# A change to a kernel

A Trainium2 kernel in raw Bass. Each change is traced through the code before it is run; then its result is given, and at the end why.

## The inputs

From the reference program:

~~~python
kernel_name = 'mk_prb_d1_jaxref_r8_7519e2'
~~~

The reference program's inputs, by name, type and shape:

~~~text
L0_attn_x: float32 [4, 1024, 128]
L0_attn_rby: float32 [3]
L0_attn_Wq: float32 [128, 128]
L0_attn_bq: float32 [128]
L0_attn_Wk: float32 [128, 128]
L0_attn_bk: float32 [128]
L0_attn_Wv: float32 [128, 128]
L0_attn_bv: float32 [128]
L0_attn_Wo: float32 [128, 128]
L0_attn_bo: float32 [128]
L0_attn_ln_gamma: float32 [128]
L0_attn_ln_beta: float32 [128]
L0_ffn_gate_w: float32 [128, 8]
L0_ffn_gate_b: float32 [8]
L0_ffn_w1: float32 [8, 128, 512]
L0_ffn_b1: float32 [8, 512]
L0_ffn_w2: float32 [8, 512, 128]
L0_ffn_b2: float32 [8, 128]
~~~

## The kernel

This version passes the check below. Parts that the changes do not touch are left out, as marked.

~~~python
from contextlib import ExitStack
import concourse.bass as bass
from concourse import mybir
F32 = mybir.dt.float32
BF16 = mybir.dt.bfloat16
F32R = mybir.dt.float32r
ALU = mybir.AluOpType
ACT = mybir.ActivationFunctionType
AX_X = mybir.AxisListType.X
P = 128
B, S, D = 4, 1024, 128
H, DK = 16, 8
NT = S // P
E, F = 8, 512
FT = F // P
CH = 512
NC = S // CH
U = 4
NG = H // U
NU = B * NG
NW = NU * NC
PARTS = 3
PROD = PARTS * PARTS * DK
KR = 96
KR2 = KR + PARTS
RING = 4
HALF = 2 * S
ITEMS = 16
LEAD = 3
PI = 3.14159265358979
PI_DOWN = 3.1415925
TILES = E * FT
CHUNKS = B * NC
LAG = 2
PARTS_STORES = PARTS * NG * 16
TAIL_STEPS = 16
ORDER = "01P23TII"
TENSION = abs(1.0 - 1.0)
PHASE = 0.1
EPS_ADAPTIVE = 0.1 * 1.2246467991473532e-16
ROUND = 1.5 * 2.0 ** 23
TWO_PI_HI = 6.28125
TWO_PI_LO = 6.283185307179586 - 6.28125
class Chain:
    def __init__(self, eng, sem):
        self.eng, self.sem, self.n, self.base, self.outer = eng, sem, 0, 0, []
    def done(self, ins):
        ins.then_inc(self.sem, 1)
        self.n += 1
    def settle(self):
        self.eng.wait_ge(self.sem, self.base + self.n)
    def link(self, ins):
        self.done(ins)
        self.settle()
    def turn(self, i, per_turn):
        self.outer.append((self.base, self.n, per_turn))
        self.base = self.base + i * per_turn
    def end_turns(self, turns):
        self.base, start, per_turn = self.outer.pop()
        assert self.n - start == per_turn, (self.n - start, per_turn)
        self.n = start + turns * per_turn
def row(vec, n=P):
    return vec.partition_broadcast(n)
def build(nc, x, rby, wqT, bq, wkT, bk, wvT, bv, woT, bo, gamma, beta, gate_w, gate_b, w1, b1T, w2, b2T,
          ident_in, freq, pos, rank_in, out):
    with ExitStack() as whole:
        def sb(ctx, name, shape, dt=F32):
            return ctx.enter_context(nc.sbuf_tensor(name, shape, dt))
        def sem(name):
            return whole.enter_context(nc.semaphore(name))
        qk_parts = nc.dram_tensor("qk_parts", (2, NU, PARTS, DK, U, S), BF16, kind="Internal").ap()
        mask_rows = nc.dram_tensor("mask_rows", (B, E, S), BF16, kind="Internal").ap()
        xp_rows = nc.dram_tensor("xp_rows", (B, S, D), F32, kind="Internal").ap()
        attn_sums = nc.dram_tensor("attn_sums", (2, B, P, S), F32, kind="Internal").ap()
        bank = whole.enter_context(nc.psum_tensor("bank", [P, 8, CH], F32))
        X = sb(whole, "X", [P, B * NT, D])
        V = sb(whole, "V", [P, B * NT, D])
# ... lines 78 to 149 left out
        max_ready = sem("max_ready")
        max_turned = sem("max_turned")
        maxT_ready = sem("maxT_ready")
        maxT_parts = sem("maxT_parts")
# ... lines 154 to 157 left out
        av_done = sem("av_done")
        sums_out = sem("sums_out")
        sums_stored = sem("sums_stored")
# ... lines 161 to 175 left out
        def two_banks(i):
            return bank[:, i:i + 2, :].rearrange("p c s -> p (c s)")
        with ExitStack() as experts:
# ... lines 179 to 184 left out
            XTH = sb(experts, "XTH", [P, B * S], F32R)
            XTL = sb(experts, "XTL", [P, B * S], F32R)
            with ExitStack() as one:
# ... lines 188 to 215 left out
                def tiles(t, b):
                    return t[:, bass.ds(b * NT, NT), :]
                def spread(t):
                    return t.unsqueeze(2).to_broadcast([P, NT, E])
                ranks = order[:].unsqueeze(1).to_broadcast([P, NT, E])
                with nc.Block() as block:
                    @block.sync
                    def _(sp):
                        xv = x.rearrange("b (t p) d -> p (b t) d", p=P)
                        for b in range(B):
                            sp.dma_start(X[:, b * NT:(b + 1) * NT, :], xv[:, b * NT:(b + 1) * NT, :]).then_inc(x_in[b], 16)
                        for dst, src in ((ident[:], ident_in), (gw[:], gate_w), (wq[:], wqT), (wk[:], wkT), (wv[:], wvT)):
                            sp.dma_start(dst, src).then_inc(weights_in, 16)
                        for dst, src in ((B1[:], b1T), (B2[:], b2T), (wo[:], woT)):
                            sp.dma_start(dst, src).then_inc(late_in, 16)
                        def move(b, first=False):
                            if not first:
                                sp.wait_ge(low_ready, 2 * b)
                            pair = bass.ds(b * (E // B), E // B)
                            sp.dma_start(raw[:, 0], w1[pair].rearrange("e d f -> d e f")).then_inc(experts_in, 16)
                            for i in range(E // B):
                                sp.dma_start(raw[:, 1, i, :].rearrange("p (t d) -> p t d", d=D),
                                             w2[bass.ds(b * (E // B) + i, 1)].rearrange(
                                                 "o (t p) d -> p (o t) d", p=P)).then_inc(experts_in, 16)
                            sp.wait_ge(xp_ready, b + 1)
                            sp.dma_start(xp_rows[bass.ds(b, 1)].rearrange("o (t p) d -> p (o t) d", p=P),
                                         xs[:]).then_inc(xp_stored, 16)
                            sp.wait_ge(maskT_ready, b + 1)
                            sp.dma_start(mask_rows[bass.ds(b, 1)].rearrange("o e s -> (o e) s"),
                                         maskT[:]).then_inc(mask_stored, 16)
                            for m, ready, stored in ((0, q_parts, q_stored), (1, k_parts, k_stored)):
                                sp.wait_ge(ready, b + 1)
                                for n in range(PARTS):
                                    for g in range(NG):
                                        rows = slice(g * U * DK, (g + 1) * U * DK)
                                        sp.dma_start(qk_parts[m, bass.ds(b * NG + g, 1), n].rearrange(
                                            "o d u s -> u (o d) s"), parts[rows, m, n, :]).then_inc(stored, 16)
                        move(0, first=True)
                        with sp.Fori(1, B) as b:
                            move(b)
                        sp.wait_ge(late_in, 3 * 16)
                        sp.wait_ge(xp_stored, B * 16)
                        sp.wait_ge(mask_stored, B * 16)
                        sp.wait_ge(q_stored, B * PARTS_STORES)
                        sp.wait_ge(k_stored, B * PARTS_STORES)
                    @block.scalar
                    def _(act):
# ... lines 263 to 273 left out
                        nc.scalar.activation(std, var, ACT.Sqrt).then_inc(std_ready, 1)
                        def front(b, first=False):
                            if not first:
                                act.wait_ge(gate_ready, b)
                                act.wait_ge(xn_split, b)
                            act.wait_ge(xn_turned, b + 1)
                            nc.scalar.copy(xnT[:], two_banks(0)).then_inc(xnT_ready, 1)
                            nc.scalar.copy(XTH[:, bass.ds(b * S, S)], two_banks(0)).then_inc(xnT_ready, 1)
                            act.wait_ge(xp_turned, b + 1)
                            nc.scalar.copy(xpT[:], two_banks(2)).then_inc(xpT_ready, 1)
                            act.wait_ge(prob_in, b + 1)
                            nc.scalar.activation(gate[:, 2], gate[:, 1], ACT.Exp).then_inc(prob_exp, 1)
# ... lines 286 to 301 left out
                            act.wait_ge(q_rest, b + 1)
                            nc.scalar.copy(parts[:, 0, 1, :], q32[:]).then_inc(q_second, 1)
                            act.wait_ge(k_rest, b + 1)
                            nc.scalar.copy(parts[:, 1, 1, :], k32[:]).then_inc(k_second, 1)
                            if not first:
                                act.wait_ge(mask_stored, b * 16)
                            act.wait_ge(mask_turned, b + 1)
                            nc.scalar.copy(maskT[:], bank[0:E, 6:8, :].rearrange("p c s -> p (c s)")).then_inc(maskT_ready, 1)
                            if not first:
                                act.wait_ge(low_ready, 2 * b)
                            act.wait_ge(experts_in, b * (3 * 16) + 3 * 16)
                            pair = bass.ds(b * (E // B), E // B)
                            nc.scalar.copy(W1H[:, pair, :], raw[:, 0]).then_inc(high_ready, 1)
                            nc.scalar.copy(W2H[:, pair, :], raw[:, 1]).then_inc(high_ready, 1)
                        front(0, first=True)
                        with act.Fori(1, B) as b:
                            front(b)
                    @block.vector
                    def _(dve):
# ... lines 321 to 368 left out
                        ch.link(v.reciprocal(rstd, rstd))
                        def normalise(b, first=False):
                            if not first:
                                dve.wait_ge(xn_turned, b)
# ... lines 373 to 379 left out
                        GATE_STEPS = 16
                        def front(b, ahead=True):
                            dve.wait_ge(xnT_ready, 2 * b + 2)
                            v.tensor_tensor(XTL[:, bass.ds(b * S, S)], xnT[:], XTH[:, bass.ds(b * S, S)].bitcast(F32),
# ... lines 384 to 421 left out
                    @block.gpsimd
                    def _(pool):
                        tt = nc.gpsimd.tensor_tensor
                        def encode(b, first=False):
                            pool.wait_ge(xn_ready, b + 1)
                            if not first:
                                pool.wait_ge(xp_turned, b)
                                pool.wait_ge(xp_stored, b * 16)
                            tt(xs[:], xc[:], pe_[:], ALU.add).then_inc(xp_ready, 1)
                        def front(b, ahead=True):
                            pool.wait_ge(k_read, 2 * b + 2)
                            tt(k32[:], k32[:], parts[:, 1, 0, :], ALU.subtract).then_inc(k_rest, 1)
                            if ahead:
                                encode(b + 1)
                            pool.wait_ge(k_second, b + 1)
                            tt(parts[:, 1, 2, :], k32[:], parts[:, 1, 1, :], ALU.subtract).then_inc(k_parts, 1)
                            pool.wait_ge(high_ready, 2 * b + 2)
                            pair = bass.ds(b * (E // B), E // B)
                            tt(W1L[:, pair, :], raw[:, 0], W1H[:, pair, :].bitcast(F32),
                               ALU.subtract).then_inc(low_ready, 1)
                            tt(W2L[:, pair, :], raw[:, 1], W2H[:, pair, :].bitcast(F32),
                               ALU.subtract).then_inc(low_ready, 1)
                        pool.wait_ge(pe_ready, 1)
                        encode(0, first=True)
                        with pool.Fori(0, B - 1) as b:
                            front(b)
                        front(B - 1, ahead=False)
                    @block.tensor
                    def _(pe):
                        mm, turned = nc.tensor.matmul, nc.tensor.transpose
                        pe.wait_ge(weights_in, 5 * 16)
                        def front(b, first=False):
                            if not first:
                                pe.wait_ge(k_read, 2 * b)
                            pe.wait_ge(xn_ready, b + 1)
                            for t in range(NT):
                                last = turned(bank[:, t // 4, (t % 4) * P:(t % 4 + 1) * P], xc[:, t, :], ident[:])
                            last.then_inc(xn_turned, 1)
                            if not first:
                                pe.wait_ge(v_read, b)
                            pe.wait_ge(xp_ready, b + 1)
                            for t in range(NT):
                                last = turned(bank[:, 2 + t // 4, (t % 4) * P:(t % 4 + 1) * P], xs[:, t, :], ident[:])
                            last.then_inc(xp_turned, 1)
                            if not first:
                                pe.wait_ge(maskT_ready, b)
                            pe.wait_ge(xnT_ready, 2 * b + 2)
                            for t in range(NT):
                                last = mm(bank[:, 7, t * E:(t + 1) * E], xnT[:, t * P:(t + 1) * P], gw[:], start=True, stop=True)
                            last.then_inc(gate_ready, 1)
                            pe.wait_ge(xpT_ready, b + 1)
                            for c in range(NC):
                                last = mm(bank[:, 4 + c, :], wq[:], xpT[:, c * CH:(c + 1) * CH], start=True, stop=True)
                            last.then_inc(q_ready, 1)
                            for c in range(NC):
                                last = mm(bank[:, c, :], wk[:], xpT[:, c * CH:(c + 1) * CH], start=True, stop=True)
                            last.then_inc(k_ready, 1)
                            for t in range(NT):
                                last = mm(bank[:, 2 + t // 4, (t % 4) * P:(t % 4 + 1) * P], xpT[:, t * P:(t + 1) * P], wv[:],
                                          start=True, stop=True)
                            last.then_inc(v_ready, 1)
                            pe.wait_ge(mask_ready, b + 1)
                            for t in range(NT):
                                last = turned(bank[0:E, 6 + t // 4, (t % 4) * P:(t % 4 + 1) * P], mask[:, t, :], ident[:])
                            last.then_inc(mask_turned, 1)
                        front(0, first=True)
                        with pe.Fori(1, B) as b:
                            front(b)
            HIDDEN = (0, 1, 6, 7)
            CREDIT_SPLIT, CREDIT_USED, CREDIT_RELU, CREDIT_SUM, CREDIT_BASE = 2, 4, 8, 2, 1
            with ExitStack() as one:
                mask_all = sb(one, "mask_all", [P, 2, E, CH], BF16)
                hid = sb(one, "hid", [P, 2, CH])
                HH = sb(one, "HH", [P, FT, CH], F32R)
                HL = sb(one, "HL", [P, FT, CH], F32R)
                masked = sb(one, "masked", [P, 2, CH])
                acc = sb(one, "acc", [P, CH])
                with nc.Block() as block:
                    @block.sync
                    def _(sp):
                        def load_mask(c):
                            b, half = c >> 1, c & 1
                            if not isinstance(c, int):
                                b = b & (B - 1)
                                sp.compute_val(b)
                                sp.compute_val(half)
                                sp.wait_ge(mask_spread, c * 16)
                                sp.wait_ge(sum_read, (c - 1) * E + CREDIT_SUM)
                            elif c:
                                sp.wait_ge(mask_spread, c * 16)
                            sp.dma_start(mask_all[:, bass.ds(half, 1)].rearrange("p o e s -> p (o e) s"),
                                         mask_rows[bass.ds(b, 1), :, bass.ds(half * CH, CH)].rearrange(
                                             "o e s -> (o e) s").partition_broadcast(P)).then_inc(mask_spread, 16)
                        load_mask(0)
                        load_mask(1)
                        with sp.Fori(2, CHUNKS) as c:
                            load_mask(c)
                        sp.wait_ge(mask_spread, CHUNKS * 16)
                    @block.scalar
                    def _(act):
                        with act.Fori(0, CHUNKS) as c:
                            for j in range(TILES):
                                e, t, n = j // FT, j % FT, c * TILES + j
                                act.wait_ge(hid_ready, n + 1)
                                act.wait_ge(hid_split, n - 1 + CREDIT_SPLIT)
                                act.wait_ge(hid_used, n - 3 + CREDIT_USED)
                                nc.scalar.activation(hid[:, j % 2, :], bank[:, HIDDEN[t], :], ACT.Relu,
                                                     bias=B1[:, e, t:t + 1]).then_inc(hid_relu, 1)
                                nc.scalar.activation(HH[:, t, :], bank[:, HIDDEN[t], :], ACT.Relu,
                                                     bias=B1[:, e, t:t + 1]).then_inc(hid_relu, 1)
                    @block.vector
                    def _(dve):
                        v = nc.vector
                        v.memset(masked[:, 0, 0:1], 0.0).then_inc(hid_split, CREDIT_SPLIT)
                        v.memset(masked[:, 0, 1:2], 0.0).then_inc(hid_used, CREDIT_USED)
                        v.memset(masked[:, 0, 2:3], 0.0).then_inc(hid_relu, CREDIT_RELU)
                        v.memset(masked[:, 0, 3:4], 0.0).then_inc(sum_read, CREDIT_SUM)
                        v.memset(masked[:, 0, 4:5], 0.0).then_inc(base_ready, CREDIT_BASE)
                        def split(c, j):
                            n = c * TILES + j
                            dve.wait_ge(hid_relu, 2 * n + 2 + CREDIT_RELU)
                            v.tensor_tensor(HL[:, j % FT, :], hid[:, j % 2, :], HH[:, j % FT, :].bitcast(F32),
                                            ALU.subtract).then_inc(hid_split, 1)
                        def take(c, e, first=False):
                            n = c * E + e
                            dve.wait_ge(hid_used, n * FT + FT + CREDIT_USED)
                            if e == 0:
                                dve.wait_ge(mask_spread, c * 16 + 16)
                                if not first:
                                    dve.wait_ge(acc_turned, c)
                            dst = acc[:] if e == 0 else masked[:, e % 2, :]
                            v.scalar_tensor_tensor(dst, bank[:, 2 + e % 2, :], B2[:, e:e + 1],
                                                   mask_all[:, bass.ds(c & 1, 1), e, :].rearrange("p o s -> p (o s)"),
                                                   ALU.add, ALU.mult).then_inc(sum_read, 1)
                        def add(c, e):
                            dve.wait_ge(sum_read, c * E + e + 1 + CREDIT_SUM)
                            if e > 1:
                                dve.wait_ge(acc_ready, c * (E - 1) + e - 1)
                            v.tensor_tensor(acc[:], acc[:], masked[:, e % 2, :], ALU.add).then_inc(acc_ready, 1)
                        def give(c):
                            dve.wait_ge(acc_turned, c + 1)
                            xt = X[:, bass.ds(c * (NT // NC), NT // NC), :]
                            v.tensor_tensor(xt, xt, bank[:, 5, :].rearrange("p (t d) -> p t d", d=D),
                                            ALU.add).then_inc(base_ready, 1)
                        def chunk(c, first=False):
                            for j in range(TILES):
                                e = j // FT
                                split(c, j)
                                if j % FT == 2 and e:
                                    take(c, e - 1, first)
                                if j % FT == 3 and e > 1:
                                    add(c, e - 1)
                                if not first and j == 2:
                                    take(c - 1, E - 1)
                                if not first and j == 3:
                                    add(c - 1, E - 1)
                                if not first and j == 7:
                                    give(c - 1)
                        dve.wait_ge(beta_added, B)
                        chunk(0, first=True)
                        with dve.Fori(1, CHUNKS) as c:
                            chunk(c)
                        take(CHUNKS - 1, E - 1)
                        add(CHUNKS - 1, E - 1)
                        give(CHUNKS - 1)
                    @block.gpsimd
                    def _(pool):
                        for b in range(B):
                            xt = X[:, b * NT:(b + 1) * NT, :]
                            nc.gpsimd.tensor_tensor(xt, xt, beta_row[:].unsqueeze(1).to_broadcast([P, NT, D]),
                                                    ALU.add).then_inc(beta_added, 1)
                    @block.tensor
                    def _(pe):
                        mm, turned = nc.tensor.matmul, nc.tensor.transpose
                        def first_weights(c, j):
                            e, t, n = j // FT, j % FT, c * TILES + j
                            pe.wait_ge(hid_relu, 2 * (n - 3) + CREDIT_RELU)
                            dst, cols, at = bank[:, HIDDEN[t], :], slice(t * P, (t + 1) * P), bass.ds(c * CH, CH)
                            mm(dst, W1H[:, e, cols], XTH[:, at], start=True, stop=False)
                            mm(dst, W1H[:, e, cols], XTL[:, at], start=False, stop=False)
                            mm(dst, W1L[:, e, cols], XTH[:, at], start=False, stop=True).then_inc(hid_ready, 1)
                        def second_weights(c, j):
                            e, t = j // FT, j % FT
                            if t == 0:
                                pe.wait_ge(sum_read, c * E + e - 1 + CREDIT_SUM)
                            pe.wait_ge(hid_split, c * TILES + j + 1 + CREDIT_SPLIT)
                            dst, cols = bank[:, 2 + e % 2, :], slice(t * P, (t + 1) * P)
                            mm(dst, W2H[:, e, cols], HH[:, t, :], start=(t == 0), stop=False)
                            mm(dst, W2H[:, e, cols], HL[:, t, :], start=False, stop=False)
                            last = mm(dst, W2L[:, e, cols], HH[:, t, :], start=False, stop=(t == FT - 1))
                            last.then_inc(hid_used, 1)
                        def turn(c):
                            pe.wait_ge(acc_ready, c * (E - 1) + E - 1)
                            pe.wait_ge(base_ready, c + CREDIT_BASE)
                            for t in range(NT // NC):
                                last = turned(bank[:, 5, t * P:(t + 1) * P], acc[:, t * P:(t + 1) * P], ident[:])
                            last.then_inc(acc_turned, 1)
                        def chunk(c, first=False):
                            for j in range(TILES):
                                first_weights(c, j)
                                if j >= LAG:
                                    second_weights(c, j - LAG)
                                elif not first:
                                    second_weights(c - 1, TILES + j - LAG)
                                if j == 5 and not first:
                                    turn(c - 1)
                        chunk(0, first=True)
                        with pe.Fori(1, CHUNKS) as c:
                            chunk(c)
                        second_weights(CHUNKS - 1, TILES - 2)
                        second_weights(CHUNKS - 1, TILES - 1)
                        turn(CHUNKS - 1)
        STEPS = NT
        WIDE = (4, 5, 0, 1)
        CREDIT_AV, CREDIT_EXP, CREDIT_ITEM, CREDIT_PAIR = STEPS, 2, 2, 1
        CREDIT_MAX, CREDIT_SUMS = PARTS * 16, 2 * U * 16
        UC = U * S
        LOADS = 2 * PARTS
        CREDIT_UNIT = LOADS * 16
        with ExitStack() as two:
            QS = sb(two, "QS", [KR2, RING * UC], BF16)
            KS = sb(two, "KS", [KR2, RING * UC], BF16)
            probs = sb(two, "probs", [P, 2, U, CH])
            VS = sb(two, "VS", [P, STEPS, U, 32])
            row_max = sb(two, "row_max", [P, ITEMS])
            neg_max = sb(two, "neg_max", [P, ITEMS])
            maxT = sb(two, "maxT", [ITEMS, P])
            zeros = sb(two, "zeros", [ITEMS, P])
            max_rest = sb(two, "max_rest", [ITEMS, P])
            max_parts = sb(two, "max_parts", [ITEMS, PARTS, P], BF16)
            sums = sb(two, "sums", [P, 2, CH])
            blank = sb(two, "blank", [KR - PROD, S], BF16)
            one_row = sb(two, "one_row", [PARTS, S], BF16)
            with nc.Block() as block:
                @block.sync
                def _(sp):
                    def ahead(*values):
                        for value in values:
                            if not isinstance(value, int):
                                sp.compute_val(value)
                    def load_unit(u):
                        slot = u & (RING - 1)
                        ahead(slot)
                        cols = bass.ds(slot * UC, UC)
                        sp.wait_ge(unit_in, u * (LOADS * 16) + CREDIT_UNIT)
                        for i in range(PARTS):
                            rows = slice(i * PARTS * DK, (i + 1) * PARTS * DK)
                            sp.dma_start(KS[rows, cols], qk_parts[1, bass.ds(u, 1)].rearrange(
                                "o n d u s -> (o n d) (u s)")).then_inc(unit_in, 16)
                            q = qk_parts[0, bass.ds(u, 1), i].rearrange("o d u s -> (o d) (u s)")
                            sp.dma_start(QS[rows, cols], q.unsqueeze(0).to_broadcast([PARTS, DK, UC])).then_inc(unit_in, 16)
                    def load_max(v):
                        slot = v & (2 * RING - 1)
                        ahead(slot)
                        sp.wait_ge(maxT_parts, v + 2)
                        sp.wait_ge(max_in, v * (PARTS * 16) + CREDIT_MAX)
                        for n in range(PARTS):
                            sp.dma_start(QS[KR + n:KR + n + 1, bass.ds(slot * HALF, HALF)],
                                         max_parts[:, n, :]).then_inc(max_in, 16)
                    def store_sums(w):
                        b, g, c = (w >> 3) & (B - 1), (w >> 1) & (NG - 1), w & (NC - 1)
                        ahead(b, g, c)
                        sp.wait_ge(sums_out, w + 1 + CREDIT_PAIR)
                        sp.wait_ge(sums_stored, w * (U * 16) + CREDIT_SUMS)
                        for u in range(U):
                            dst = attn_sums[:, bass.ds(b, 1), bass.ds(g * (U * DK) + u * DK, DK), bass.ds(c * CH, CH)]
                            sp.dma_start(dst.rearrange("m o d q -> (m o) d q"),
                                         sums[32 * u:32 * u + 2 * DK, bass.ds(c, 1), :]).then_inc(sums_stored, 16)
                    with sp.Fori(0, RING) as u:
                        load_unit(u)
                    with sp.Fori(0, LEAD) as v:
                        load_max(v)
                    load_max(LEAD)
                    with sp.Fori(0, NU - RING) as u:
                        store_sums(2 * u)
                        load_max(2 * u + (LEAD + 1))
                        store_sums(2 * u + 1)
                        ahead((u + RING) & (RING - 1))
                        sp.wait_ge(av_done, u * (NC * STEPS) + (NC * STEPS + CREDIT_AV))
                        load_unit(u + RING)
                        load_max(2 * u + (LEAD + 2))
                    with sp.Fori(2 * (NU - RING), NW - LEAD - 1) as w:
                        store_sums(w)
                        load_max(w + (LEAD + 1))
                    with sp.Fori(NW - LEAD - 1, NW) as w:
                        store_sums(w)
                    sp.wait_ge(sums_stored, NW * (U * 16) + CREDIT_SUMS)
                @block.tensor
                def _(pe):
                    mm = nc.tensor.matmul
                    def max_item(i, v):
                        if i == 0:
                            pe.wait_ge(unit_in, (v >> 1) * (LOADS * 16) + (LOADS * 16 + CREDIT_UNIT))
                        pe.wait_ge(item_read, v * ITEMS + (i - 1 + CREDIT_ITEM))
                        head, tile = i // NT, i % NT
                        at = (v & 7) * HALF + head * S
                        for c in range(NC):
                            last = mm(bank[:, 2 * (i % 2) + c, :], QS[0:KR, bass.ds(at + tile * P, P)],
                                      KS[0:KR, bass.ds(at + c * CH, CH)], start=True, stop=True)
                        last.then_inc(item_ready, 1)
                    def turn_max(v):
                        pe.wait_ge(max_ready, v + 1)
                        nc.tensor.transpose(bank[0:ITEMS, 7, 0:P], neg_max[:], ident[:]).then_inc(max_turned, 1)
                    def logits(w, t, u, wide=False, after_narrow=False):
                        if t == 0 and u == 0:
                            pe.wait_ge(max_in, (w >> 1) * (2 * PARTS * 16) + (2 * PARTS * 16 + CREDIT_MAX))
                        back = U if wide and not (after_narrow and t == 0) else 2
                        pe.wait_ge(exp_out, w * (STEPS * U) + (t * U + u + 1 - back + CREDIT_EXP))
                        at = ((w >> 1) & (RING - 1)) * UC + u * S
                        mm(bank[:, WIDE[u] if wide else 4 + u % 2, :], KS[:, bass.ds(at + t * P, P)],
                           QS[:, bass.ds(at + (w & 1) * CH, CH)], start=True, stop=True).then_inc(logits_ready, 1)
                    def product(w, t):
                        if t == 0:
                            pe.wait_ge(sums_out, w + CREDIT_PAIR)
                        pe.wait_ge(v_staged, (w >> 1) * STEPS + (t + 1))
                        pe.wait_ge(exp_out, w * (STEPS * U) + (t * U + U + CREDIT_EXP))
                        for u in range(U):
                            last = mm(bank[32 * u:32 * u + 32, 6, :], VS[:, t, u, :], probs[:, t % 2, u, :],
                                      start=(t == 0), stop=(t == STEPS - 1))
                        last.then_inc(av_done, 1)
                    def pair(w, items=True, turn=True, before=True):
                        wide = dict(wide=not items, after_narrow=turn)
                        if not items and turn:
                            pe.wait_ge(item_read, NW * ITEMS + CREDIT_ITEM)
                        for t in range(STEPS):
                            k = 0
                            for what in (ORDER if items else "01P2T3"):
                                if what in "0123":
                                    logits(w, t, int(what), **wide)
                                elif what == "I":
                                    max_item(2 * t + k, w + LEAD)
                                    k += 1
                                elif what == "P" and t:
                                    product(w, t - 1)
                                elif what == "P" and before:
                                    product(w - 1, STEPS - 1)
                                elif what == "T" and turn and t == 1:
                                    turn_max(w + (LEAD - 1))
                            if "T" not in ORDER and turn and t == 2:
                                turn_max(w + (LEAD - 1))
                    pe.wait_ge(pads_first, 2 * 16)
                    for i in range(ITEMS):
                        max_item(i, 0)
                    pe.wait_ge(pads_rest, 3 * 16)
                    with pe.Fori(1, LEAD) as v:
                        for i in range(ITEMS):
                            max_item(i, v)
                            if i == 3:
                                turn_max(v - 1)
                    pair(0, before=False)
                    with pe.Fori(1, NW - LEAD) as w:
                        pair(w)
                    pair(NW - LEAD, items=False)
                    with pe.Fori(NW - LEAD + 1, NW) as w:
                        pair(w, items=False, turn=False)
                    product(NW - 1, STEPS - 1)
                @block.scalar
                def _(act):
                    def pad(dst, src, signal):
                        rows, times = src.shape[0], dst.shape[1] // S
                        act.dma_start(dst.rearrange("p (n s) -> p n s", s=S),
                                      src[:].unsqueeze(1).to_broadcast([rows, times, S])).then_inc(signal, 16)
                    act.wait_ge(blank_ready, 2)
                    for operand in (KS, QS):
                        pad(operand[PROD:KR, 0:UC], blank, pads_first)
                    for operand in (KS, QS):
                        pad(operand[PROD:KR, UC:RING * UC], blank, pads_rest)
                    pad(KS[KR:KR2, :], one_row, pads_rest)
                    def exponentials(w, wide):
                        for t in range(STEPS):
                            act.wait_ge(av_done, w * STEPS + (t - 1 + CREDIT_AV))
                            for u in range(U):
                                act.wait_ge(logits_ready, w * (STEPS * U) + (t * U + u + 1))
                                nc.scalar.activation(probs[:, t % 2, u, :], bank[:, WIDE[u] if wide else 4 + u % 2, :],
                                                     ACT.Exp).then_inc(exp_out, 1)
                    with act.Fori(0, NW - LEAD) as w:
                        exponentials(w, wide=False)
                    with act.Fori(NW - LEAD, NW) as w:
                        exponentials(w, wide=True)
                @block.vector
                def _(dve):
                    v_ = nc.vector
                    v_.memset(blank[:], 0.0).then_inc(blank_ready, 1)
                    v_.memset(one_row[:], 1.0).then_inc(blank_ready, 1)
                    v_.memset(row_max[:, 0:1], 0.0).then_inc(item_read, CREDIT_ITEM)
                    v_.memset(row_max[:, 1:2], 0.0).then_inc(exp_out, CREDIT_EXP)
                    v_.memset(row_max[:, 2:3], 0.0).then_inc(av_done, CREDIT_AV)
                    v_.memset(row_max[:, 3:4], 0.0).then_inc(sums_stored, CREDIT_SUMS)
                    v_.memset(row_max[:, 4:5], 0.0).then_inc(max_in, CREDIT_MAX)
                    v_.memset(row_max[:, 7:8], 0.0).then_inc(unit_in, CREDIT_UNIT)
                    v_.memset(row_max[:, 5:6], 0.0).then_inc(sums_out, CREDIT_PAIR)
                    v_.memset(row_max[:, 6:7], 0.0).then_inc(maxT_parts, 1)
                    def reduce_item(i, v):
                        dve.wait_ge(item_ready, v * ITEMS + (i + 1))
                        v_.tensor_reduce(row_max[:, i:i + 1], two_banks(2 * (i % 2)), AX_X,
                                         ALU.max).then_inc(item_read, 1)
                    def negate(v):
                        dve.wait_ge(item_read, v * ITEMS + (ITEMS + CREDIT_ITEM))
                        v_.tensor_scalar(neg_max[:], row_max[:], -1.0, None, ALU.mult).then_inc(max_ready, 1)
                        dve.wait_ge(max_ready, v + 1)
                    def take_turned(v):
                        dve.wait_ge(max_turned, v + 1)
                        dve.wait_ge(maxT_parts, v + 1)
                        v_.tensor_copy(maxT[:], bank[0:ITEMS, 7, 0:P]).then_inc(maxT_ready, 1)
                    def take_sums(w):
                        dve.wait_ge(av_done, w * STEPS + (STEPS + CREDIT_AV))
                        dve.wait_ge(sums_stored, w * (U * 16) + CREDIT_SUMS - U * 16)
                        v_.tensor_copy(sums[:, bass.ds(w & 1, 1), :].rearrange("p o q -> p (o q)"),
                                       bank[:, 6, :]).then_inc(sums_out, 1)
                    def pair(w, items=True, turn=True, before=True):
                        if before:
                            take_sums(w - 1)
                        for t in range(STEPS):
                            if items:
                                reduce_item(2 * t, w + LEAD)
                            if turn and t == 2:
                                take_turned(w + (LEAD - 1))
                            if items:
                                reduce_item(2 * t + 1, w + LEAD)
                        if items:
                            negate(w + LEAD)
                    for i in range(ITEMS):
                        reduce_item(i, 0)
                    negate(0)
                    with dve.Fori(1, LEAD) as v:
                        for i in range(ITEMS):
                            reduce_item(i, v)
                            if i == 4:
                                take_turned(v - 1)
                        negate(v)
                    pair(0, before=False)
                    with dve.Fori(1, NW - LEAD) as w:
                        pair(w)
                    pair(NW - LEAD, items=False)
                    with dve.Fori(NW - LEAD, NW) as w:
                        take_sums(w)
                @block.gpsimd
                def _(pool):
                    ch = Chain(pool, pool_chain)
                    def stage_v(u, t):
                        pool.wait_ge(av_done, u * (NC * STEPS) + (t + 1))
                        pool.wait_ge(ones_set, 1)
                        at = bass.ds(((u >> 2) & (B - 1)) * NT + t, 1)
                        nc.gpsimd.tensor_copy(VS[:, t, :, 0:DK],
                                              V[:, at, bass.ds((u & (NG - 1)) * (U * DK), U * DK)].rearrange(
                                                  "p o (u d) -> p (o u) d", d=DK)).then_inc(v_staged, 1)
                    def split_max(v):
                        pool.wait_ge(maxT_ready, v + 1)
                        pool.wait_ge(max_in, v * (PARTS * 16) + CREDIT_MAX)
                        pool.wait_ge(ones_set, 1)
                        ch.link(nc.gpsimd.tensor_tensor(max_parts[:, 0, :], maxT[:], zeros[:], ALU.add))
                        ch.link(nc.gpsimd.tensor_tensor(max_rest[:], maxT[:], max_parts[:, 0, :], ALU.subtract))
                        ch.link(nc.gpsimd.tensor_tensor(max_parts[:, 1, :], max_rest[:], zeros[:], ALU.add))
                        nc.gpsimd.tensor_tensor(max_parts[:, 2, :], max_rest[:], max_parts[:, 1, :],
                                                ALU.subtract).then_inc(maxT_parts, 1)
                    nc.gpsimd.memset(zeros[:], 0.0)
                    nc.gpsimd.memset(VS[:], 1.0).then_inc(ones_set, 1)
                    for t in range(STEPS):
                        stage_v(0, t)
                    split_max(0)
                    split_max(1)
                    with pool.Fori(0, NU - 1) as u:
                        ch.turn(u, 2 * 3)
                        split_max(2 * u + 2)
                        stage_v(u + 1, 0)
                        stage_v(u + 1, 1)
                        split_max(2 * u + 3)
                        for t in range(2, STEPS):
                            stage_v(u + 1, t)
                        ch.end_turns(NU - 1)
        with ExitStack() as three:
            numer = sb(three, "numer", [P, B, S])
            denom = sb(three, "denom", [P, B, S])
            XP = sb(three, "XP", [P, B * NT, D])
            outT = sb(three, "outT", [P, 2, S])
            y = sb(three, "y", [P, 2, NT, D])
            result = sb(three, "result", [P, 2, NT, D])
            bn2 = sb(three, "bn2", [P, NT, 6])
            mean_var2 = sb(three, "mean_var2", [P, NT, 2])
            v8, s8, r8, shift = (sb(three, n, [P, 2, NT]) for n in ("v8", "s8", "r8", "shift"))
            with nc.Block() as block:
                @block.sync
                def _(sp):
                    ov = out.rearrange("b (t p) d -> b p t d", p=P)
                    for b in range(B):
                        for m, dst in ((1, denom), (0, numer)):
                            sp.dma_start(dst[:, b, :], attn_sums[m, b]).then_inc(tail_in[b], 16)
                        sp.dma_start(XP[:, b * NT:(b + 1) * NT, :],
                                     xp_rows[b].rearrange("(t p) d -> p t d", p=P)).then_inc(tail_xp[b], 16)
                    for b in range(B):
                        sp.wait_ge(result_ready, b + 1)
                        sp.dma_start(ov[b], result[:, b % 2]).then_inc(result_out, 16)
                        sp.wait_ge(result_out, b * 16 + 16)
                @block.scalar
                def _(act):
                    for b in range(B):
                        act.wait_ge(row_var, b + 1)
                        nc.scalar.activation(s8[:, b % 2], v8[:, b % 2], ACT.Sqrt).then_inc(row_std, 1)
                        act.wait_ge(row_scale, b + 1)
                        for t in range(NT):
                            last = nc.scalar.activation(y[:, b % 2, t, :], y[:, b % 2, t, :], ACT.Identity,
                                                        bias=shift[:, b % 2, t:t + 1], scale=r8[:, b % 2, t:t + 1])
                        last.then_inc(row_norm, NT)
                @block.tensor
                def _(pe):
                    for b in range(B):
                        pe.wait_ge(outT_ready, b + 1)
                        if b >= 2:
                            pe.wait_ge(y_ready, b - 1)
                        for t in range(NT):
                            last = nc.tensor.matmul(bank[:, 2 * (b % 2) + t // 4, (t % 4) * P:(t % 4 + 1) * P],
                                                    outT[:, b % 2, t * P:(t + 1) * P], wo[:], start=True, stop=True)
                        last.then_inc(proj_ready, 1)
                @block.vector
                def _(dve):
                    v = nc.vector
                    ch = Chain(dve, tail_chain)
                    def divide(b):
                        dve.wait_ge(tail_in[b], 32)
                        if b >= 2:
                            dve.wait_ge(proj_ready, b - 1)
                        ch.link(v.reciprocal(denom[:, b, :], denom[:, b, :]))
                        v.scalar_tensor_tensor(outT[:, b % 2, :], numer[:, b, :], OUT_FACTOR, denom[:, b, :],
                                               ALU.mult, ALU.mult).then_inc(outT_ready, 1)
                    def statistics(b):
                        dve.wait_ge(proj_ready, b + 1)
                        dve.wait_ge(xpb_ready, b + 1)
                        if b >= 2:
                            dve.wait_ge(result_ready, b - 1)
                        h = b % 2
                        v.tensor_tensor(y[:, h], two_banks(2 * h).rearrange("p (t d) -> p t d", d=D),
                                        XP[:, b * NT:(b + 1) * NT, :], ALU.add).then_inc(y_ready, 1)
                        dve.wait_ge(y_ready, b + 1)
                        for t in range(NT):
                            ch.done(v.bn_stats(bn2[:, t, :], y[:, h, t, :]))
                        ch.settle()
                        for t in range(NT):
                            ch.done(v.bn_aggr(mean_var2[:, t, :], bn2[:, t, :]))
                        ch.settle()
                        v.tensor_scalar(v8[:, h], mean_var2[:, :, 1], LN_EPS, None, ALU.add).then_inc(row_var, 1)
                    def scale_rows(b):
                        h = b % 2
                        dve.wait_ge(row_std, b + 1)
                        ch.link(v.reciprocal(r8[:, h], s8[:, h]))
                        ch.link(v.tensor_tensor(r8[:, h], r8[:, h], v8[:, h], ALU.mult))
                        ch.link(v.tensor_tensor(r8[:, h], r8[:, h], s8[:, h], ALU.add))
                        ch.link(v.tensor_scalar(r8[:, h], r8[:, h], 0.5, None, ALU.mult))
                        ch.link(v.reciprocal(r8[:, h], r8[:, h]))
                        v.scalar_tensor_tensor(shift[:, h], mean_var2[:, :, 0], -1.0, r8[:, h], ALU.mult,
                                               ALU.mult).then_inc(row_scale, 1)
                        dve.wait_ge(row_scale, b + 1)
                    def gammas(b):
                        h = b % 2
                        dve.wait_ge(row_norm, (b + 1) * NT)
                        v.tensor_tensor(y[:, h], y[:, h], gam_row[:].unsqueeze(1).to_broadcast([P, NT, D]),
                                        ALU.mult).then_inc(gam_done, 1)
                    divide(0)
                    for b in range(B):
                        statistics(b)
                        if b + 1 < B:
                            divide(b + 1)
                        scale_rows(b)
                        if b:
                            gammas(b - 1)
                    gammas(B - 1)
                @block.gpsimd
                def _(pool):
                    tt = nc.gpsimd.tensor_tensor
                    def residual(b):
                        pool.wait_ge(tail_xp[b], 16)
                        xp = XP[:, b * NT:(b + 1) * NT, :]
                        tt(xp, xp, bo_row[:].unsqueeze(1).to_broadcast([P, NT, D]), ALU.add).then_inc(xpb_ready, 1)
                    residual(0)
                    residual(1)
                    for b in range(B):
                        if b + 2 < B:
                            residual(b + 2)
                        if b >= 2:
                            pool.wait_ge(result_out, (b - 1) * 16)
                        pool.wait_ge(gam_done, b + 1)
                        tt(result[:, b % 2], y[:, b % 2], X[:, b * NT:(b + 1) * NT, :], ALU.add).then_inc(result_ready, 1)
def kernel(**inputs):
# ... lines 1004 to 1006 left out
    def take(name):
        return np.asarray(inputs[name])
    nc = bacc.Bacc("TRN2", target_bir_lowering=False, num_devices=1)
    laid = {
        "x": take("L0_attn_x"), "rby": take("L0_attn_rby"),
# ... lines 1012 to 1025 left out
    for name, a in laid.items():
        arrays[f"in_{name}"] = np.ascontiguousarray(a)
        args.append(nc.dram_tensor(f"in_{name}", arrays[f"in_{name}"].shape, mybir.dt.from_np(a.dtype),
                                   kind="ExternalInput").ap())
    out = nc.dram_tensor("out_0", (B, S, D), F32, kind="ExternalOutput").ap()
# ... lines 1031 to 1033 left out
~~~

## The check

Each version is built for the chip and then run in the instruction-level simulator with its race detector on. The run must end, and the outputs must be finite and agree with the reference within bounds. A version can fail by a data race, a semaphore race, a deadlock, NaN or inf, wrong values, a read of memory that it has not written, or a refusal by the build. The simulator fills memory that was never written with NaN and refuses most reads of bytes that still belong to an earlier tile.

## Change 1, to the kernel above

~~~diff
--- before.py
+++ after.py
@@ -787,17 +787,35 @@
                     for operand in (KS, QS):
                         pad(operand[PROD:KR, UC:RING * UC], blank, pads_rest)
                     pad(KS[KR:KR2, :], one_row, pads_rest)
-                    def exponentials(w, wide):
+                    def take_turned(v):
+                        act.wait_ge(max_turned, v + 1)
+                        act.wait_ge(maxT_parts, v + 1)
+                        nc.scalar.copy(maxT[:], bank[0:ITEMS, 7, 0:P]).then_inc(maxT_ready, 1)
+                    def take_sums(w):
+                        act.wait_ge(av_done, w * STEPS + (STEPS + CREDIT_AV))
+                        act.wait_ge(sums_stored, w * (U * 16) + CREDIT_SUMS - U * 16)
+                        nc.scalar.copy(sums[:, bass.ds(w & 1, 1), :].rearrange("p o q -> p (o q)"),
+                                       bank[:, 6, :]).then_inc(sums_out, 1)
+                    def exponentials(w, wide=False, turn=True, before=True):
                         for t in range(STEPS):
                             act.wait_ge(av_done, w * STEPS + (t - 1 + CREDIT_AV))
                             for u in range(U):
                                 act.wait_ge(logits_ready, w * (STEPS * U) + (t * U + u + 1))
                                 nc.scalar.activation(probs[:, t % 2, u, :], bank[:, WIDE[u] if wide else 4 + u % 2, :],
                                                      ACT.Exp).then_inc(exp_out, 1)
-                    with act.Fori(0, NW - LEAD) as w:
-                        exponentials(w, wide=False)
-                    with act.Fori(NW - LEAD, NW) as w:
-                        exponentials(w, wide=True)
+                                if before and t == 0 and u == 1:
+                                    take_sums(w - 1)
+                                if turn and t == 2 and u == 1:
+                                    take_turned(w + (LEAD - 1))
+                    for v in range(LEAD - 1):
+                        take_turned(v)
+                    exponentials(0, before=False)
+                    with act.Fori(1, NW - LEAD) as w:
+                        exponentials(w)
+                    exponentials(NW - LEAD, wide=True)
+                    with act.Fori(NW - LEAD + 1, NW) as w:
+                        exponentials(w, wide=True, turn=False)
+                    take_sums(NW - 1)
                 @block.vector
                 def _(dve):
                     v_ = nc.vector
@@ -819,42 +837,10 @@
                         dve.wait_ge(item_read, v * ITEMS + (ITEMS + CREDIT_ITEM))
                         v_.tensor_scalar(neg_max[:], row_max[:], -1.0, None, ALU.mult).then_inc(max_ready, 1)
                         dve.wait_ge(max_ready, v + 1)
-                    def take_turned(v):
-                        dve.wait_ge(max_turned, v + 1)
-                        dve.wait_ge(maxT_parts, v + 1)
-                        v_.tensor_copy(maxT[:], bank[0:ITEMS, 7, 0:P]).then_inc(maxT_ready, 1)
-                    def take_sums(w):
-                        dve.wait_ge(av_done, w * STEPS + (STEPS + CREDIT_AV))
-                        dve.wait_ge(sums_stored, w * (U * 16) + CREDIT_SUMS - U * 16)
-                        v_.tensor_copy(sums[:, bass.ds(w & 1, 1), :].rearrange("p o q -> p (o q)"),
-                                       bank[:, 6, :]).then_inc(sums_out, 1)
-                    def pair(w, items=True, turn=True, before=True):
-                        if before:
-                            take_sums(w - 1)
-                        for t in range(STEPS):
-                            if items:
-                                reduce_item(2 * t, w + LEAD)
-                            if turn and t == 2:
-                                take_turned(w + (LEAD - 1))
-                            if items:
-                                reduce_item(2 * t + 1, w + LEAD)
-                        if items:
-                            negate(w + LEAD)
-                    for i in range(ITEMS):
-                        reduce_item(i, 0)
-                    negate(0)
-                    with dve.Fori(1, LEAD) as v:
+                    with dve.Fori(0, NW) as v:
                         for i in range(ITEMS):
                             reduce_item(i, v)
-                            if i == 4:
-                                take_turned(v - 1)
                         negate(v)
-                    pair(0, before=False)
-                    with dve.Fori(1, NW - LEAD) as w:
-                        pair(w)
-                    pair(NW - LEAD, items=False)
-                    with dve.Fori(NW - LEAD, NW) as w:
-                        take_sums(w)
                 @block.gpsimd
                 def _(pool):
                     ch = Chain(pool, pool_chain)
~~~

### Trace

1. Hunks in order.
 - ACT hunk: `take_turned` and `take_sums` become ScalarE copies. They touch `maxT`, bank 7 partitions 0-15, `sums`, bank 6, and the semaphores max_turned, maxT_parts, maxT_ready, av_done, sums_stored and sums_out. `exponentials` calls `take_sums(w - 1)` after (t=0,u=1) and `take_turned(w + 2)` after (t=2,u=1). A prologue runs `take_turned(0)` and `take_turned(1)`, and `take_sums(NW - 1)` ends the queue.
 - DVE hunk: both copies and `pair` are removed. One loop `Fori(0, NW)` of 16 `reduce_item` plus `negate` remains, touching banks 0-3, `row_max`, `neg_max`, item_read and max_ready.
 - PE, Pool and SP are unchanged.

2. Operands. ScalarE may read PSUM and write SBUF. Both sources and destinations keep their shapes: [16,128] and [128,512]. Sources start at partition 0. These are legal.

3. Waits that left DVE with the removed blocks: `max_turned`, `maxT_parts`, `av_done` and `sums_stored`. DVE used to pass each of these before its later increments, so each was also an order for whoever waits on max_ready or item_read. The places below ask which consumers relied on that.

4. `neg_max`: does `negate(v)` overwrite it while `turn_max(v-1)` still reads it? `negate(1)` waits item_read >= 16+18 = 34, so all reduces of v=1 must be done. `reduce_item(15, 1)` waits item_ready >= 32, which `max_item(15, 1)` raises. On PE that follows `turn_max(0)`, placed after item 3 of v=1. The Trainium skill states that matmuls start and complete in program order, so the transpose has finished. In `pair(w)`, ORDER "01P23TII" puts `turn_max(w+2)` at t=1, before items 2..15 of w+3. Closed. `row_max` is protected by `dve.wait_ge(max_ready, v + 1)` after `negate`.

5. Deadlock through ACT at pair w. `take_sums(w-1)` waits av_done >= (w-1)*8+16, which is `product(w-1, 7)`. PE issues that after logits 0 and 1 of t=0 and before logits 2. It needs only the exponentials of w-1, and `exponentials` calls the copy after u=1. For w=1: logits 0,1, product(0,7), copy, then sums_out reaches 2. `product(1,0)` at t=1 waits sums_out >= 2. That is met.

6. sums_stored in the same copy: for w'=w-1 the value is w'*64+64 with credit 128, so stores 0..w'-2 must be done. `store_sums(w-3)` on SP follows at most `load_max(w)`, which needs `take_turned(w)`, placed in pair w-2. No cycle. For w'=0 and 1 the demands 64 and 128 are met by credit.

7. `take_turned(w+2)` after (t=2,u=1): its transpose was issued at t=1, before logits(w,2,1) on PE, so max_turned is coming. maxT_parts >= w+3 means `split_max(w+1)`. For w+1 = 2u+3 Pool first does `stage_v(u+1, 1)`, needing product(2u+1,1), which runs in pair 2u+1 at t=2; the demand is in pair 2u+2. For w+1=2u+2 it is earlier still. `split_max(v)` also waits for `load_max(v-1)`. With v=2u+3 that is load_max(2u+2), after store_sums(2u-2), copied in pair 2u-1. No cycle.

8. Tail: with NW=32 (B*NG=16 units, two halves), `exponentials(29, wide=True)` takes turn 31, PE `pair(29, items=False)` issues `turn_max(31)`, then w=30,31 have turn off. `take_sums(31)` waits for `product(31, 7)`, which PE issues last. Counts agree: 32 turns, 32 sums.

9. Bank 7 in steady state: does `turn_max(w+2)` overwrite bank 7 before `take_turned(w+1)` read it? The latter sits in ACT's pair w-1 at t=2. PE in pair w runs `product(w-1, 7)` at t=0, which waits exp_out >= (w-1)*32+34, covering exponentials issued later than that copy on ACT's strict FIFO. `turn_max(w+2)` at t=1 is behind it. Closed for w>=1.

10. Bank 7 at `turn_max(2)` in pair 0, against `take_turned(1)`: logits(0,0,0) waits max_in >= 96+48 = 144, so `load_max(0)` and `load_max(1)` are complete. `load_max(1)` waits maxT_parts >= 3, hence `split_max(1)`, hence maxT_ready >= 2, hence the copy of turn 1. Closed.

11. Bank 7 at `turn_max(1)` against `take_turned(0)`. PE's prologue at v=2, i=3 runs `turn_max(1)`: `pe.wait_ge(max_ready, v + 1)` with value 2, then the transpose writes `bank[0:ITEMS, 7, 0:P]`. max_ready reaches 2 by `negate(1)` on DVE. Before the change DVE ran `take_turned(0)` at i=4 of v=1, ahead of `negate(1)`, so value 2 implied the copy. Now DVE reaches `negate(1)` through item_ready, item_read and its own max_ready only.

12. Could another wait order them? PE's waits from `turn_max(0)` up to there are item_read (DVE only), `unit_in` >= 96+96+96 = 288 for v=2 (the DVE credit and SP loads of units 0 and 1), and max_ready. `load_unit` waits only unit_in. `pads_rest` was waited before v=1, and ACT issues those DMAs before `take_turned(0)`, so it says nothing of the copy. No wait leads from maxT_ready, maxT_parts or exp_out to PE before pair 0.
 ACT's copy waits `max_turned` >= 1 and `maxT_parts` >= 1. The second is met by the credit alone. Nothing makes ACT finish before PE's second transpose. The same 16 partitions and 128 columns of bank 7 are read by ScalarE and written by TensorE, unordered. The Trainium skill states that two engines on one bank and quadrant must be kept apart by semaphores. A late copy would read turn 1's maxima as turn 0's.

13. New semaphore readers: `maxT_parts` >= 1 for v=0 can be met only by the DVE credit, since Pool's first increment needs this very copy. At v=1, value 2 needs both credit and split 0. No ambiguous increment there.

14. Weighing: progress holds in every loop, and the steady state is ordered by exp_out and max_in. The prologue leaves one write-after-read on bank 7 without any order. About 16 items of work lie between the two transposes, so timing would probably favour the copy and the values would likely be right. A detector that follows semaphore order would nevertheless report it. Forecast: a data race between `turn_max(1)` and `take_turned(0)`.

Verdict before the run: it fails with a data race (chance of passing: 13 in 100).

### Result

The version failed with a data race.

~~~text
PsumBankConflict: PSUM bank conflict (core 0): PE WRITE(bank) and the earlier Activation READ(bank) both use PSUM bank 7, partitions 0-31, and nothing orders them: the earlier instruction is Activation instruction #585 and engine PE is only synchronized with Activation instructions through #579.
Prior Instruction I-4743 : ACT TensorCopy wait:S[maxT_parts]>=1 out=[dt.float32@maxT_set:[[128, 16], [1, 128]]] in=[dt.float32@bank_set+3584:[[4096, 16], [1, 128]]]  update:S[maxT_ready]++1
Current Instruction I-3229 :  PE Matmult wait:S[max_ready]>=R[PE_PE___fori_3160_i_snap_3163] out=[dt.float32@bank_set+3584:[[4096, 16], [1, 128]]] in=[dt.float32@ident_set:[[128, 128], [1, 128]], dt.float32@neg_max_set:[[16, 128], [1, 16]]] start_tensor_calc=True stop_tensor_calc=True is_transpose=True tile_size=(128, 32) tile_position=(0, 0)  update:S[max_turned]++1
~~~

## Trying a fix

Step 11 found this fault: the message's PE write waiting on max_ready is `turn_max(1)`, and ACT #585, waiting for maxT_parts >= 1, is the copy in `take_turned(0)`. PE needs an order behind that copy; `split_max(0)` supplies it through maxT_parts, whose credit covers turn 0.

~~~diff
--- before.py
+++ after.py
@@ -721,4 +721,5 @@
                         last.then_inc(item_ready, 1)
                     def turn_max(v):
+                        pe.wait_ge(maxT_parts, v + 1)
                         pe.wait_ge(max_ready, v + 1)
                         nc.tensor.transpose(bank[0:ITEMS, 7, 0:P], neg_max[:], ident[:]).then_inc(max_turned, 1)
~~~

maxT_parts >= v + 1 counts the credit and splits 0 to v - 1, and each split waits for its copy, so bank 7 has been read. The new risk is deadlock: `turn_max(w + 2)` now needs `split_max(w + 1)`, whose Pool predecessors need products no later than pair w - 1. The prologue needs split 0, which rests on credits. The uncounted split v follows the transpose. A second hidden race remains possible. Chance of passing: 86 in 100.

The patched version passed the check.

The pass confirms the cause and, in the simulator, the absence of deadlock; the patched version was not run on a chip. The patch cures the fault but adds more order than needed: for odd v, `turn_max(v)` now waits for `split_max(v - 1)`, not only for its copy, so the two can no longer overlap. For even v from 2 on that order already stood: the logits of pair v - 2 wait on `max_in` for `load_max(v - 1)`, which waits for that split. The forecast's "rests on credits" is incomplete: split 0 also waits for copy 0 and for `ones_set`.

## Why change 1 failed

The deciding rule comes from the Trainium skill's page on PSUM: accesses of two engines to one bank and quadrant need a semaphore between them. Before the change these lines were protected by DVE's program order, with the copy of turn 0 at `i == 4` of `v = 1`, ahead of `negate(1)`. The chip does not arbitrate, so a late copy could collide or read turn 1's data.

The trace in hindsight. The forecast was right, and by the right cause: steps 11 and 12 decided it. One step is false. Step 5 says of `product(0,7)` and its like, "It needs only the exponentials of w-1". The product also waits for `v_staged`, at `((w - 1) >> 1) * STEPS + 8`. For w = 1 that is 8, met by Pool's prologue `stage_v(0, t)`; for later w the `stage_v` calls stand behind splits and products that were issued before pair w's own, so the step's finding stands. The pass of the patched version supports the no-deadlock steps 5 to 8 in the simulator, since it keeps the ACT order. The run brought out no second fault.

To carry over. When a PSUM access moves from one engine to another, take each access to that bank and quadrant, before it and after it, that now comes from a different engine, and check, prologue trips included, that some chain of waits still orders the two.
